# A change to a kernel

A Trainium2 kernel in raw Bass. Each change is traced through the code before it is run; then its result is given, and at the end why.

## The inputs

From the reference program:

~~~python
kernel_name = 'mk_rec_standalone_d1_rec_r8_a6f00c'
_drawn_inputs = setup_inputs
def setup_inputs(seed: int=0):
    np.random.seed(seed)
    _w = jnp.asarray
    def _rec_inputs():
        import jax
        import jax.numpy as jnp
        _rk = jax.random.key(seed)
        r_sequence_ids = jax.random.randint(jax.random.fold_in(_rk, 1), (1024, 200), 35, 109962, jnp.int32)
        return r_sequence_ids
    r_sequence_ids = _rec_inputs()
    def _L0_rec_setup():
        import jax, jax.numpy as jnp
        import numpy as np
        N_ITEMS = 12500
        HIDDEN = 512
        BATCH = 64
        SEQ = 200
        key = jax.random.key(seed)
        k1, k2, k3 = jax.random.split(key, 3)
        sequence_ids = jax.random.randint(k1, (BATCH, SEQ), 0, 13750, dtype=jnp.int64 if jax.config.jax_enable_x64 else jnp.int32)
        emb_table = jax.random.normal(k2, (N_ITEMS, HIDDEN), dtype=jnp.float32) * 0.02
        proj_w = jax.random.normal(k3, (HIDDEN, N_ITEMS), dtype=jnp.float32) * 0.02
        proj_b = jnp.zeros((N_ITEMS,), dtype=jnp.float32)
        return {'sequence_ids': sequence_ids, 'emb_table': emb_table, 'proj_w': proj_w, 'proj_b': proj_b}
    _L0_rec_all = _L0_rec_setup()
    _L0_rec_in = {k: v for k, v in _L0_rec_all.items() if k in ('emb_table', 'proj_w', 'proj_b')}
    del _L0_rec_all
    return {'r_sequence_ids': r_sequence_ids, 'L0_rec_emb_table': _L0_rec_in['emb_table'], 'L0_rec_proj_w': _L0_rec_in['proj_w'], 'L0_rec_proj_b': _L0_rec_in['proj_b']}
def setup_inputs(seed=0):
    import zlib
    import numpy as np
    out = dict(_drawn_inputs(seed))
    spreads = {'L0_rec_proj_b': (0.0, 0.1)}
    factors = {'L0_rec_emb_table': 2.918, 'L0_rec_proj_w': 2.914}
    for name, (base, spread) in spreads.items():
        noise = np.random.default_rng([zlib.crc32(name.encode()), seed]).standard_normal(out[name].shape)
        drawn = base * np.exp(spread * noise) if base else spread * noise
        out[name] = jnp.asarray(drawn.astype(out[name].dtype))
    for name, factor in factors.items():
        out[name] = (out[name] * factor).astype(out[name].dtype)
    return out
~~~

## The kernel

This version passes the check below. Parts that the changes do not touch are left out, as marked.

~~~python
import concourse.bass as bass
from concourse import mybir
from contextlib import ExitStack
def mean_embedding_projection(nc, ids, table, proj, bias, out, FAST=26,
                              JOIN=(0, 10, 14, 17, 20, 22, 24, 26)):
    F32, F32R, BF16 = mybir.dt.float32, mybir.dt.float32r, mybir.dt.bfloat16
    I32, U32 = mybir.dt.int32, mybir.dt.uint32
    ALU, ACT, AX = mybir.AluOpType, mybir.ActivationFunctionType, mybir.AxisListType
    P = 128
    USERS, SEQ = ids.shape
    ITEMS, HID = table.shape
    TILES = USERS // P
    K = HID // P
    TOP = 8
    BW = 500
    NB = ITEMS // BW
    BACK = 1
    TURNS = TOP // BACK
    ROUNDS = 5
    SORTED = ROUNDS * TOP
    REST = SORTED - FAST
    REST_AT = 18
    LISTED = -(-FAST // TOP) * TOP
    RAW, SPLIT, BIAS, ROWS, PLACED, BANKS = 2, 5, 4, 12, 2, 6
    CH = 2
    ON_PE, DIAGS = 1, 4
    EARLY_TILES = 4
    PART_AT = (0, 32, 64)
    BIAS_ROWS = PART_AT[-1] + NB
    COLS = FAST * TILES
    GROUP, STAGE = 2, 6
    AGAIN = LISTED - FAST
    MORE = -(-(SEQ - FAST) // TOP)
    KEY_OPS = 4
    SORT_OPS = KEY_OPS + 2 * ROUNDS
    SORT_FIRST, SORT_AHEAD = 4, 2
    SORT_NEXT, SELECT_NEXT = (3, 7, 11, 15, 19), 23
    TURN_AHEAD, MEAN_AHEAD, REST_AHEAD, SUM_AHEAD = 1, 3, 3, 3
    RAW_AT, PARTS_AT = 2, 3
    VALUES, PLACE, TOTALS, BEFORE = P, P + REST, 2 * P, 2 * P + 2 * TILES
# ... lines 41 to 44 left out
    LOADS = start[-1] + NB
# ... lines 46 to 52 left out
    units = [(q, first + m) for q, first, n in steps for m in range(n)]
    UNITS = len(units)
# ... lines 55 to 57 left out
    joined = [min(r for r, (_, x) in enumerate(units) if x == t) for t in range(TILES)]
# ... lines 59 to 63 left out
    EARLY = joined[EARLY_TILES]
    assert all(not r < EARLY < r + n for r, _, _, n in stores)
    late = sorted({q for q, _ in units[EARLY:]})
    late_first = [min(r for r, (x, _) in enumerate(units) if x == q and r >= EARLY) for q in late]
    late_last = [max(r for r, (x, _) in enumerate(units) if x == q) for q in late]
    def column_due(c):
        t, j = divmod(c, FAST)
        begin, end = joined[t - 1] - MEAN_AHEAD + 1 if t > 1 else 0, joined[t] - SUM_AHEAD
        return begin + (end - begin) * j // (FAST - 1)
    split_due = [None] * SPLIT + [min(last_unit[q - SPLIT] + 1, first_unit[q] - 1) for q in range(SPLIT, LOADS)]
    w_view = proj.rearrange("(k p) n -> p k n", p=P)
    out_view = out.rearrange("(m p) n -> p m n", p=P)
# ... lines 76 to 78 left out
    with ctx:
        def sb(name, shape, dt):
            return ctx.enter_context(nc.sbuf_tensor(name, shape, dt))
        def sem(name):
            return ctx.enter_context(nc.semaphore(name))
# ... lines 84 to 87 left out
        index = sb("index", [P, TILES, SORTED], U32)
# ... lines 89 to 101 left out
        before = sb("before", [P, TILES], F32)
# ... lines 103 to 109 left out
        mask = sb("mask", [P, TILES, FAST], F32)
        diag = sb("diag", [P, DIAGS, P], F32)
        pick = sb("pick", [BIAS_ROWS, NB], BF16)
        placed = sb("placed", [P, PLACED, P], F32)
# ... lines 114 to 117 left out
        rest_rows = sb("rest_rows", [P, HID], F32)
        rest_mean = sb("rest_mean", [P, HID], F32)
        rows = sb("rows", [P, ROWS, HID], F32)
        mean = sb("mean", [P, HID], F32)
        ident = sb("ident", [P, P], F32)
        mean_hi = sb("mean_hi", [P, TILES, K * P], F32R)
        mean_lo = sb("mean_lo", [P, TILES, K * P], F32R)
        fb_key = sb("fb_key", [P, SEQ + AGAIN], F32)
        fb_top = sb("fb_top", [P, TOP], F32)
        fb_index = sb("fb_index", [P, TOP], U32)
        fb_rows = sb("fb_rows", [P, BACK, HID], F32)
        w_raw = sb("w_raw", [P, RAW, K, BW], F32)
        w_hi = sb("w_hi", [P, SPLIT, K, BW], F32R)
        w_lo = sb("w_lo", [P, SPLIT, K, BW], F32R)
        bias_sb = sb("bias_sb", [P, BIAS, BW], F32)
        stage = sb("stage", [P, STAGE, GROUP, BW], F32)
        slot_row = diag[:, 0].bitcast(I32)
        start_area = stage[:].rearrange("p g m n -> p (g m n)")
        valid = start_area[:, 0:TILES * SEQ].rearrange("p (t s) -> p t s", t=TILES)
        over = start_area[:, TILES * SEQ:TILES * (SEQ + MORE)].rearrange("p (t r) -> p t r", t=TILES)
        bias_raw = bias_sb[0:BIAS_ROWS, RAW_AT]
        bias_parts = bias_sb[0:BIAS_ROWS, PARTS_AT].bitcast(BF16)[:, 0:BW]
        acc = ctx.enter_context(nc.psum_tensor("acc", [P, BANKS, 512], F32))
        turned = ctx.enter_context(nc.psum_tensor("turned", [P, K * P], F32))
        sums = ctx.enter_context(nc.psum_tensor("sums", [P, HID], F32))
# ... lines 143 to 158 left out
        s_rest = sem("rests_summed")
# ... lines 160 to 165 left out
        s_added = sem("columns_added_by_tensor")
        s_summed = sem("columns_summed")
        s_cleared = sem("sums_cleared")
        s_mean = sem("means_ready")
# ... lines 170 to 174 left out
        s_fb_rows = sem("branch_rows_gathered")
        s_pool_passed = sem("pool_passed")
        s_dve_passed = sem("dve_passed")
        s_raw = [sem(f"w_loaded{i}") for i in range(RAW)]
        s_bias = [sem(f"bias_loaded{i}") for i in range(BIAS)]
        s_w_hi = sem("w_hi_ready")
        s_w_lo = sem("w_lo_ready")
# ... lines 182 to 185 left out
        s_diag = sem("diagonals_ready")
# ... lines 187 to 192 left out
        block = ctx.enter_context(nc.Block())
        def further(engine, t):
            return engine.value_load(need[0:1, t + TILES:t + TILES + 1], min_val=0, max_val=MORE)
        def further_before(engine, t):
            return engine.value_load(need[0:1, t:t + 1], min_val=0, max_val=MORE * TILES)
        def wait_moved(engine, n):
            if n <= EARLY:
                engine.wait_ge(s_moved_early, n)
            else:
                engine.wait_ge(s_moved, n - EARLY)
        def wait_used(engine, n):
            if n <= FAST * ON_PE:
                engine.wait_ge(s_added, n)
            else:
                engine.wait_ge(s_summed, n - FAST * ON_PE)
        @block.sync
        def _(sp):
            def load_w(q):
                if q >= RAW:
                    sp.wait_ge(s_w_lo, q - RAW + 1)
                sp.dma_start(w_raw[:, q % RAW], w_view[:, :, bass.ts(q % NB, BW)]).then_inc(s_raw[q % RAW], 16)
            def load_bias(i):
                if i == PARTS_AT:
                    sp.wait_ge(s_product, EARLY)
                elif i >= BIAS:
                    sp.wait_ge(s_moved, late_last[i - BIAS] + 1 - EARLY)
                sp.dma_start(bias_sb[:, i % BIAS], bias_view[late[i] % NB:late[i] % NB + 1].to_broadcast([P, BW])).then_inc(
                    s_bias[i % BIAS], 16)
            def store(g):
                r, q, first, n = stores[g]
                wait_moved(sp, r + n)
                sp.dma_start(out_view[:, first:first + n, bass.ts(q % NB, BW)],
                             stage[:, g % STAGE, 0:n]).then_inc(s_stored[g % STAGE], 16)
            sp.dma_start(ids_sb[:, 0], ids_view[:, 0]).then_inc(s_ids0, 16)
            sp.dma_start(ids_sb[:, 1:], ids_view[:, 1:]).then_inc(s_ids, 16)
            for q in range(RAW):
                load_w(q)
            sp.wait_ge(s_bias_zero, 1)
            for at in PART_AT:
                sp.dma_start(bias_raw[at:at + NB], bias_view).then_inc(s_bias_raw, 16)
            for q in range(RAW, SPLIT + RAW):
                load_w(q)
            sp.wait_ge(s_bias_parts, 3)
            for r in range(UNITS):
                for g in range(len(stores)):
                    if stores[g][0] + stores[g][3] - 1 == r:
                        store(g)
                for q in range(SPLIT + RAW, LOADS):
                    if split_due[q - RAW] == r:
                        load_w(q)
                for i in range(len(late)):
                    if r == (joined[EARLY_TILES - 1] if i < PARTS_AT else EARLY if i == PARTS_AT else late_last[i - BIAS]):
                        load_bias(i)
            for i in range(STAGE):
                sp.wait_ge(s_stored[i], 16 * len(range(i, len(stores), STAGE)))
        @block.gpsimd
        def _(pool):
            def alone():
                pool.sem_inc(s_pool_passed, 1)
            pool.memset(ident[:], 0.0).then_inc(s_ident, 1)
            pool.wait_ge(s_ident, 1)
            pool.affine_select(out=ident[:], in_=ident[:], compare_op=ALU.not_equal, fill=1.0, base=0,
                               pattern=[[-1, P]], channel_multiplier=1).then_inc(s_ident, 1)
            pool.iota(limit[:], pattern=[[TOP, MORE]], base=FAST, channel_multiplier=0).then_inc(s_ident, 1)
            pool.iota(slot_row, pattern=[[1, P]], base=0, channel_multiplier=0).then_inc(s_ident, 1)
            pool.iota(slot_col[:], pattern=[[1, 1]], base=0, channel_multiplier=1).then_inc(s_ident, 1)
            pool.memset(ones_b[:], 1.0).then_inc(s_ident, 1)
            pool.wait_ge(s_ident, 6)
            pool.affine_select(out=earlier[:], in_=ones_b[:], compare_op=ALU.is_ge, fill=0.0, base=-1,
                               pattern=[[1, P]], channel_multiplier=-1).then_inc(s_ident, 1)
            def gather(dst, column):
                return pool.indirect_dma_start(
                    out=dst, out_offset=None, in_=table,
                    in_offset=bass.IndirectOffsetOnAxis(ap=column, axis=0),
                    bounds_check=ITEMS - 1, oob_is_err=False)
            for t in range(TILES):
                for j in range(FAST):
                    c = FAST * t + j
                    if j == REST_AT:
                        pool.wait_ge(s_rest_index, t + 1)
                        if t:
                            pool.wait_ge(s_rest, t)
                        else:
                            pool.wait_ge(s_rest_zeroed, 1)
                        alone()
                        gather(rest_rows[:], rest_index[:, t:t + 1]).then_inc(s_rest_rows, 16)
                    if j % TOP == 0:
                        pool.wait_ge(s_index, ROUNDS * t + j // TOP + 1)
                    if c % CH == 0:
                        if c < ROWS:
                            pool.wait_ge(s_zeroed, c // CH + 1)
                        else:
                            wait_used(pool, c - ROWS + CH)
                        alone()
                    elif j % TOP == 0:
                        alone()
                    gather(rows[:, c % ROWS], index[:, t, j:j + 1]).then_inc(s_rows[c % ROWS], 16)
                pool.wait_ge(s_need, 1)
                rounds = further(pool, t)
                with pool.If(rounds > 0):
                    rounds_before = further_before(pool, t)
                    with pool.Fori(0, rounds) as r:
                        for turn in range(TURNS):
                            pool.wait_ge(s_fb_go, TURNS * (rounds_before + r) + (turn + 1))
                            alone()
                            for c in range(BACK):
                                gather(fb_rows[:, c], fb_index[:, BACK * turn + c:BACK * turn + c + 1]).then_inc(
                                    s_fb_rows, 16)
        @block.scalar
        def _(act):
            def clear(g):
                nc.scalar.activation(rows[:, CH * g:CH * (g + 1)].rearrange("p c d -> p (c d)"),
                                     zero[:, 0:1].to_broadcast([P, CH * HID]), ACT.Copy).then_inc(s_zeroed, 1)
            def diagonal(c):
                if c >= DIAGS:
                    act.wait_ge(s_added, c - DIAGS + 1)
                t, j = divmod(c, FAST)
                nc.scalar.activation(diag[:, c % DIAGS], ident[:], ACT.Copy, scale=mask[:, t, j:j + 1]).then_inc(s_diag, 1)
            def move_out(r):
                g = max(x for x in range(len(stores)) if stores[x][0] <= r)
                if r == stores[g][0] and g >= STAGE:
                    act.wait_ge(s_stored[g % STAGE], 16 * (g // STAGE))
                act.wait_ge(s_product, r + 1)
                nc.scalar.activation(stage[:, g % STAGE, r - stores[g][0]], acc[:, r % BANKS, 0:BW],
                                     ACT.Copy).then_inc(s_moved_early, 1)
            def w_high(q):
                if q >= SPLIT:
                    act.wait_ge(s_product, last_unit[q - SPLIT] + 1)
                act.wait_ge(s_raw[q % RAW], 16 * (q // RAW + 1))
                nc.scalar.activation(w_hi[:, q % SPLIT], w_raw[:, q % RAW], ACT.Copy).then_inc(s_w_hi, 1)
            def mean_high(t):
                act.wait_ge(s_turned, t + 1)
                nc.scalar.activation(mean_hi[:, t], turned[:], ACT.Copy).then_inc(s_mean_hi, 1)
            def place(t):
                act.wait_ge(s_rest_index, t + 1)
                nc.scalar.activation(placed[:, t % PLACED], turned[:, 0:P], ACT.Copy).then_inc(s_placed, 1)
            def rest_share(t):
                if t < ON_PE:
                    act.wait_ge(s_added, FAST * (t + 1))
                else:
                    act.wait_ge(s_rest, t + 1)
                nc.scalar.activation(rest_mean[:], turned[:], ACT.Copy,
                                     scale=inv_count[:, t:t + 1]).then_inc(s_rest_mean, 1)
            act.wait_ge(s_const, 1)
            for g in range(ROWS // CH):
                clear(g)
            nc.scalar.activation(rest_rows[:], zero[:, 0:1].to_broadcast([P, HID]), ACT.Copy).then_inc(s_rest_zeroed, 1)
            w_high(0)
            w_high(1)
            act.wait_ge(s_bias_raw, 16 * len(PART_AT))
            nc.scalar.activation(bias_parts, bias_raw, ACT.Copy).then_inc(s_bias_hi, 1)
            act.wait_ge(s_masks, 2)
            for c in range(DIAGS):
                diagonal(c)
            place(0)
            for c in range(DIAGS, FAST):
                diagonal(c)
                if c in (14, 18, 22):
                    w_high(2 + (c - 14) // 4)
            rest_share(0)
            mean_high(0)
            for r in range(UNITS):
                if r in joined[:-1]:
                    place(joined.index(r) + 1)
                if r + TURN_AHEAD in joined[1:]:
                    mean_high(joined.index(r + TURN_AHEAD))
                if r + REST_AHEAD in joined[1:]:
                    rest_share(joined.index(r + REST_AHEAD))
                for q in range(SPLIT, LOADS):
                    if split_due[q] == r:
                        w_high(q)
# ... lines 364 to 366 left out
        def _(dve):
            def alone():
                dve.sem_inc(s_dve_passed, 1)
            def keys(dst, t, step, at):
                dve.tensor_scalar(shift[:], ids_sb[:, t], 0.0, float(ITEMS), ALU.is_lt, ALU.mult).then_inc(step, 1)
                dve.wait_ge(step, at + 1)
                dve.tensor_tensor(dst, shift[:], ids_sb[:, t], ALU.add).then_inc(step, 1)
                dve.wait_ge(step, at + 2)
                dve.tensor_scalar(dst, dst, 0.0, -1.0, ALU.max, ALU.mult).then_inc(step, 1)
                dve.wait_ge(step, at + 3)
                dve.tensor_scalar(dst, dst, float(ITEMS), 0.0, ALU.add, ALU.max).then_inc(step, 1)
                dve.wait_ge(step, at + 4)
            def sort(t, r):
                at = SORT_OPS * t
                if r == 0:
                    keys(key[:], t, s_sort, at)
                eight = top[:, t, TOP * r:TOP * (r + 1)]
                dve.max(eight, key[:]).then_inc(s_sort, 1)
                dve.wait_ge(s_sort, at + KEY_OPS + 2 * r + 1)
                dve.tensor_scalar(index[:, t, TOP * r:TOP * (r + 1)], eight, -1.0, float(ITEMS),
                                  ALU.mult, ALU.add).then_inc(s_index, 1)
                dve.match_replace(key[:], eight, key[:], -1.0).then_inc(s_sort, 1)
                dve.wait_ge(s_sort, at + KEY_OPS + 2 * r + 2)
            def add_further(t):
                rounds = further(dve, t)
                with dve.If(rounds > 0):
                    rounds_before = further_before(dve, t)
                    keys(fb_key[:, 0:SEQ], t, s_fb[t], 0)
                    at = KEY_OPS
                    for r in range(LISTED // TOP):
                        dve.max(fb_top[:], fb_key[:, 0:SEQ]).then_inc(s_fb[t], 1)
                        dve.wait_ge(s_fb[t], at + 2 * r + 1)
                        dve.match_replace(fb_key[:, 0:SEQ], fb_top[:], fb_key[:, 0:SEQ], -1.0).then_inc(s_fb[t], 1)
                        dve.wait_ge(s_fb[t], at + 2 * r + 2)
                    at += 2 * (LISTED // TOP) + 1
                    dve.tensor_copy(fb_key[:, SEQ:], fb_top[:, TOP - AGAIN:]).then_inc(s_fb[t], 1)
                    dve.wait_ge(s_fb[t], at)
                    per_round = TOP + 2
                    with dve.Fori(0, rounds) as r:
                        step = per_round * r + at
                        dve.max(fb_top[:], fb_key[:]).then_inc(s_fb[t], 1)
                        dve.wait_ge(s_fb[t], step + 1)
                        alone()
                        dve.match_replace(fb_key[:], fb_top[:], fb_key[:], -1.0).then_inc(s_fb[t], 1)
                        dve.tensor_scalar(fb_index[:], fb_top[:], -1.0, float(ITEMS), ALU.mult, ALU.add)
                        for turn in range(TURNS):
                            dve.memset(fb_rows[:], 0.0).then_inc(s_fb_go, 1)
                            done = TURNS * (rounds_before + r) + (turn + 1)
                            dve.wait_ge(s_fb_rows, 16 * BACK * done)
                            for c in range(BACK):
                                dve.tensor_tensor(sums[:], sums[:], fb_rows[:, c], ALU.add).then_inc(s_fb[t], 1)
                                dve.wait_ge(s_fb[t], step + (2 + BACK * turn + c + 1))
                            alone()
            def add_column(c):
                t, j = divmod(c, FAST)
                dve.wait_ge(s_rows[c % ROWS], 16 * (c // ROWS + 1))
                if j == 0:
                    dve.wait_ge(s_mean, t)
                    dve.tensor_scalar(sums[:], rows[:, c % ROWS], mask[:, t, j:j + 1], None, ALU.mult).then_inc(s_summed, 1)
                else:
                    dve.wait_ge(s_summed, c - FAST * ON_PE)
                    dve.scalar_tensor_tensor(sums[:], rows[:, c % ROWS], mask[:, t, j:j + 1], sums[:], ALU.mult,
                                             ALU.add).then_inc(s_summed, 1)
            def choose(t):
                if t:
                    dve.wait_ge(s_listed, t)
                dve.tensor_scalar(select[:], slots[:], through[:, t:t + 1], None, ALU.is_lt).then_inc(s_select, 1)
                dve.wait_ge(s_select, 2 * t + 1)
                dve.scalar_tensor_tensor(select[:], slots[:], before[:, t:t + 1], select[:], ALU.is_ge,
                                         ALU.mult).then_inc(s_select, 1)
            def fill_slots(t):
                dve.wait_ge(s_listed, t + 1)
                dve.tensor_scalar(rank[:], turned[:, PLACE:PLACE + 1], -1.0, own_slot[:], ALU.mult, ALU.add).then_inc(s_slot, 1)
                dve.wait_ge(s_slot, 3 * t + 1)
                dve.scalar_tensor_tensor(chosen[:], slots[:, 0:REST], rank[:], turned[:, VALUES:VALUES + REST],
                                         ALU.is_equal, ALU.mult).then_inc(s_slot, 1)
                dve.wait_ge(s_slot, 3 * t + 2)
                dve.tensor_reduce(value[:], chosen[:], AX.X, ALU.add).then_inc(s_slot, 1)
                dve.wait_ge(s_slot, 3 * t + 3)
                dve.tensor_scalar(rest_index[:, t:t + 1], value[:], -1.0, float(ITEMS),
                                  ALU.mult, ALU.add).then_inc(s_rest_index, 1)
            def mean_of(t):
                if t >= ON_PE:
                    dve.wait_ge(s_summed, FAST * (t + 1 - ON_PE))
                else:
                    if t:
                        dve.wait_ge(s_mean, t)
                    dve.memset(sums[:], 0.0).then_inc(s_cleared, 1)
                    dve.wait_ge(s_cleared, t + 1)
                add_further(t)
                if t:
                    dve.wait_ge(s_turned, t)
                dve.wait_ge(s_rest_mean, t + 1)
                dve.scalar_tensor_tensor(mean[:], sums[:], inv_count[:, t:t + 1], rest_mean[:], ALU.mult,
                                         ALU.add).then_inc(s_mean, 1)
            def mean_low(t):
                dve.wait_ge(s_mean_hi, t + 1)
                dve.tensor_tensor(mean_lo[:, t], turned[:], mean_hi[:, t].bitcast(F32), ALU.subtract).then_inc(
                    s_mean_lo, 1)
            def w_low(q):
                dve.wait_ge(s_w_hi, q + 1)
                half = K // 2
                dve.tensor_tensor(w_lo[:, q % SPLIT, 0:half], w_raw[:, q % RAW, 0:half],
                                  w_hi[:, q % SPLIT, 0:half].bitcast(F32), ALU.subtract)
                dve.tensor_tensor(w_lo[:, q % SPLIT, half:], w_raw[:, q % RAW, half:],
                                  w_hi[:, q % SPLIT, half:].bitcast(F32), ALU.subtract).then_inc(s_w_lo, 1)
            def move_out(r):
                q, _ = units[r]
                g = max(x for x in range(len(stores)) if stores[x][0] <= r)
                i = late.index(q)
                if r == late_first[i]:
                    dve.wait_ge(s_bias[i % BIAS], 16 * (i // BIAS + 1))
                if r == stores[g][0] and g >= STAGE:
                    dve.wait_ge(s_stored[g % STAGE], 16 * (g // STAGE))
                dve.wait_ge(s_product, r + 1)
                dve.tensor_tensor(stage[:, g % STAGE, r - stores[g][0]], acc[:, r % BANKS, 0:BW],
                                  bias_sb[:, i % BIAS], ALU.add).then_inc(s_moved, 1)
# ... lines 484 to 489 left out
            dve.wait_ge(s_ids, 16)
            dve.tensor_scalar(valid, ids_sb[:], float(ITEMS), None, ALU.is_lt).then_inc(s_count, 1)
            dve.wait_ge(s_count, 1)
            dve.tensor_reduce(count[:], valid, AX.X, ALU.add).then_inc(s_count, 1)
            dve.wait_ge(s_count, 2)
            dve.tensor_scalar(many[:, 0:TILES], count[:], -float(FAST), 0.0, ALU.add, ALU.max).then_inc(s_count, 1)
            dve.tensor_scalar(many[:, TILES:], count[:], float(SORTED), None, ALU.is_gt).then_inc(s_count, 1)
            dve.tensor_scalar(count1[:], count[:], 1.0, None, ALU.max).then_inc(s_count, 1)
            dve.wait_ge(s_ident, 7)
            dve.tensor_tensor(over, count[:].rearrange("p (t o) -> p t o", o=1).to_broadcast([P, TILES, MORE]),
# ... lines 500 to 529 left out
            low, lowest = (slice(at, at + NB) for at in PART_AT[1:])
            dve.tensor_tensor(pick[:], ident[0:BIAS_ROWS, 0:NB], ident[0:BIAS_ROWS, low], ALU.add).then_inc(s_pick, 1)
            dve.wait_ge(s_pick, 1)
            dve.tensor_tensor(pick[:], pick[:], ident[0:BIAS_ROWS, lowest], ALU.add).then_inc(s_pick, 1)
            w_low(0)
            dve.wait_ge(s_bias_hi, 1)
# ... lines 536 to 552 left out
                sort(1, r)
            w_low(2)
            choose(1)
            for r in range(ROUNDS):
                sort(2, r)
            w_low(3)
            for r in range(ROUNDS):
                sort(3, r)
            mean_of(0)
            mean_low(0)
            fill_slots(1)
            w_low(4)
            for r in range(UNITS):
# ... lines 566 to 569 left out
                for q in range(SPLIT, LOADS):
                    if split_due[q] == r:
                        w_low(q)
                for c in range(FAST * ON_PE, COLS):
                    if column_due(c) == r:
                        add_column(c)
                        t, j = divmod(c, FAST)
                        if SORT_FIRST <= t + SORT_AHEAD < TILES and j in SORT_NEXT:
                            sort(t + SORT_AHEAD, SORT_NEXT.index(j))
                        if t + 1 < TILES and j == SELECT_NEXT:
                            choose(t + 1)
                if r + MEAN_AHEAD in joined[1:]:
                    mean_of(joined.index(r + MEAN_AHEAD))
                if r + TURN_AHEAD + 1 in joined[1:]:
                    mean_low(joined.index(r + TURN_AHEAD + 1))
        @block.tensor
        def _(pe):
            def turn(t):
                pe.wait_ge(s_mean, t + 1)
                if t:
                    pe.wait_ge(s_mean_lo, t)
                for k in range(K):
                    last = nc.tensor.transpose(turned[:, k * P:(k + 1) * P], mean[:, k * P:(k + 1) * P], ident[:])
                last.then_inc(s_turned, 1)
            def list_rest(t):
                pe.wait_ge(s_select, 2 * t + 2)
                if t:
                    pe.wait_ge(s_mean_lo, t)
                nc.tensor.transpose(turned[:, 0:P], select[:], ident[:])
                nc.tensor.matmul(turned[:, VALUES:VALUES + REST], select[:], top[:, t, FAST:SORTED], start=True, stop=True)
                nc.tensor.matmul(turned[:, PLACE:PLACE + 1], select[:], before[:, t:t + 1],
                                 start=True, stop=True).then_inc(s_listed, 1)
            def sum_rest(t, start, stop):
                pe.wait_ge(s_placed, t + 1)
                pe.wait_ge(s_rest_rows, 16 * (t + 1))
                nc.tensor.matmul(turned[:], placed[:, t % PLACED], rest_rows[:], start=start, stop=stop).then_inc(s_rest, 1)
            def sum_column(c):
                t, j = divmod(c, FAST)
                if j == 0:
                    pe.wait_ge(s_placed, t + 1)
                if j == FAST - 1:
                    sum_rest(t, False, False)
                pe.wait_ge(s_rows[c % ROWS], 16 * (c // ROWS + 1))
                pe.wait_ge(s_diag, c + 1)
                nc.tensor.matmul(turned[:], diag[:, c % DIAGS], rows[:, c % ROWS], start=j == 0, stop=j == FAST - 1).then_inc(s_added, 1)
            pe.wait_ge(s_count, 6)
            pe.wait_ge(s_const, 2)
            pe.wait_ge(s_ident, 7)
            nc.tensor.matmul(turned[:, TOTALS:TOTALS + 2 * TILES], ones_b[:], many[:], start=True, stop=True).then_inc(s_totals, 1)
            nc.tensor.matmul(overs[0:1, 0:TILES * MORE], ones[:], start_area[:, TILES * SEQ:TILES * (SEQ + MORE)],
                             start=True, stop=True).then_inc(s_overs, 1)
            pe.wait_ge(s_count, 10)
            nc.tensor.matmul(turned[:, BEFORE:BEFORE + TILES], earlier[:], rest[:], start=True, stop=True).then_inc(s_before, 1)
            pe.wait_ge(s_count, 14)
            list_rest(0)
            for c in range(FAST):
                sum_column(c)
            turn(0)
            pe.wait_ge(s_bias_parts, 3)
            pe.wait_ge(s_pick, 2)
            for r in range(UNITS):
                q, t = units[r]
                if r + REST_AHEAD in joined[ON_PE:]:
                    sum_rest(joined.index(r + REST_AHEAD), True, True)
                if r + TURN_AHEAD in joined[1:]:
                    turn(joined.index(r + TURN_AHEAD))
                if r == joined[t]:
                    pe.wait_ge(s_mean_lo, t + 1)
                    if t + 1 < TILES:
                        list_rest(t + 1)
                if r == first_unit[q]:
                    pe.wait_ge(s_w_lo, q + 1)
                if r >= BANKS:
                    wait_moved(pe, r - BANKS + 1)
                bank = acc[:, r % BANKS, 0:BW]
                for k in range(K):
# ... lines 646 to 654 left out
_INS = ["r_sequence_ids", "L0_rec_emb_table", "L0_rec_proj_w", "L0_rec_proj_b"]
def kernel(**inputs):
# ... lines 657 to 662 left out
    for name in _INS:
        a = _np.ascontiguousarray(inputs[name])
        arrays[f"in_{name}_dram"] = a
        args.append(nc.dram_tensor(f"in_{name}_dram", a.shape, _mybir.dt.from_np(a.dtype), kind="ExternalInput").ap())
    shape = (arrays["in_r_sequence_ids_dram"].shape[0], arrays["in_L0_rec_proj_w_dram"].shape[1])
    args.append(nc.dram_tensor("out_0_dram", shape, _mybir.dt.float32, kind="ExternalOutput").ap())
# ... lines 669 to 672 left out
~~~

## The check

Each version is built for the chip and then run in the instruction-level simulator with its race detector on. The run must end, and the outputs must be finite and agree with the reference within bounds. A version can fail by a data race, a semaphore race, a deadlock, NaN or inf, wrong values, a read of memory that it has not written, or a refusal by the build. The simulator fills memory that was never written with NaN and refuses most reads of bytes that still belong to an earlier tile. The race detector takes semaphore waits and drains, with what follows from them, as order. Queue order serves between TensorE's matmuls and transposes, except in the row-tile case below; on another engine it does not order a compute instruction's write after an earlier compute instruction's read, whatever the distance. It also counts as data races, when nothing orders them, two engines on one PSUM bank and 32-partition quadrant, reads included; two matmuls from different row tiles of one tiling mode into one bank and quadrant; and two Pool instructions in which different Q7 cores both read or both write the same 16 partitions, the cores being counted from each operand's start partition. A wait on an engine's compute instruction covers its earlier compute instructions. Most reads of SBUF or PSUM bytes last written under another tensor's name are refused, padding included.

## Change 1, to the kernel above

~~~diff
--- before.py
+++ after.py
@@ -19,11 +19,12 @@
     ROUNDS = 5
     SORTED = ROUNDS * TOP
     REST = SORTED - FAST
-    REST_AT = 18
+    REST_AT = 14
     LISTED = -(-FAST // TOP) * TOP
     RAW, SPLIT, BIAS, ROWS, PLACED, BANKS = 2, 5, 4, 12, 2, 6
     CH = 2
-    ON_PE, DIAGS = 1, 4
+    ON_PE, DIAGS = (FAST, 10, 6), 4
+    RAW_MORE, MORE_LOADS = 2, 16
     EARLY_TILES = 4
     PART_AT = (0, 32, 64)
     BIAS_ROWS = PART_AT[-1] + NB
@@ -33,8 +34,7 @@
     MORE = -(-(SEQ - FAST) // TOP)
     KEY_OPS = 4
     SORT_OPS = KEY_OPS + 2 * ROUNDS
-    SORT_FIRST, SORT_AHEAD = 4, 2
-    SORT_NEXT, SELECT_NEXT = (3, 7, 11, 15, 19), 23
+    SORT_NEXT, SELECT_NEXT = (1, 5, 9, 13, 17), 19
     TURN_AHEAD, MEAN_AHEAD, REST_AHEAD, SUM_AHEAD = 1, 3, 3, 3
     RAW_AT, PARTS_AT = 2, 3
     VALUES, PLACE, TOTALS, BEFORE = P, P + REST, 2 * P, 2 * P + 2 * TILES
@@ -66,10 +66,19 @@
     late = sorted({q for q, _ in units[EARLY:]})
     late_first = [min(r for r, (x, _) in enumerate(units) if x == q and r >= EARLY) for q in late]
     late_last = [max(r for r, (x, _) in enumerate(units) if x == q) for q in late]
+    by_pe = [t < len(ON_PE) and j >= FAST - ON_PE[t] for t in range(TILES) for j in range(FAST)]
+    nth = [sum(by_pe[x] == by_pe[c] for x in range(c)) for c in range(COLS)]
+    assert all(n % CH == 0 for n in ON_PE)
     def column_due(c):
         t, j = divmod(c, FAST)
-        begin, end = joined[t - 1] - MEAN_AHEAD + 1 if t > 1 else 0, joined[t] - SUM_AHEAD
-        return begin + (end - begin) * j // (FAST - 1)
+        if by_pe[c]:
+            return joined[t] - 2 - (FAST - 1 - j) // 3
+        begin, end = joined[t - 1] - 2 if t > 1 else 0, joined[t] - SUM_AHEAD
+        return begin + (end - begin) * j // (FAST - 1 - (ON_PE[t] if t < len(ON_PE) else 0))
+    raw_slot = [q % (RAW + RAW_MORE) if q < MORE_LOADS else q % RAW for q in range(LOADS)]
+    raw_turn = [sum(raw_slot[x] == raw_slot[q] for x in range(q + 1)) for q in range(LOADS)]
+    raw_last = [max((x for x in range(q) if raw_slot[x] == raw_slot[q]), default=None) for q in range(LOADS)]
+    assert MORE_LOADS < JOIN[TILES // 2]
     split_due = [None] * SPLIT + [min(last_unit[q - SPLIT] + 1, first_unit[q] - 1) for q in range(SPLIT, LOADS)]
     w_view = proj.rearrange("(k p) n -> p k n", p=P)
     out_view = out.rearrange("(m p) n -> p m n", p=P)
@@ -120,6 +129,12 @@
         rows = sb("rows", [P, ROWS, HID], F32)
         mean = sb("mean", [P, HID], F32)
         ident = sb("ident", [P, P], F32)
+        with ExitStack() as over_means:
+            raw_more = []
+            for part in ("hi", "lo"):
+                over_means.enter_context(nc.sbuf_tensor(f"before_raw_{part}", [P, TILES // 2, K * P], F32))
+                raw_more.append(over_means.enter_context(nc.sbuf_tensor(f"raw_at_{part}", [P, K, BW], F32)))
+                over_means.enter_context(nc.sbuf_tensor(f"behind_raw_{part}", [P, TILES // 2 * K * P - K * BW], F32))
         mean_hi = sb("mean_hi", [P, TILES, K * P], F32R)
         mean_lo = sb("mean_lo", [P, TILES, K * P], F32R)
         fb_key = sb("fb_key", [P, SEQ + AGAIN], F32)
@@ -127,11 +142,17 @@
         fb_index = sb("fb_index", [P, TOP], U32)
         fb_rows = sb("fb_rows", [P, BACK, HID], F32)
         w_raw = sb("w_raw", [P, RAW, K, BW], F32)
+        with ExitStack() as over_halves:
+            last_halves = []
+            for part in ("hi", "lo"):
+                over_halves.enter_context(nc.sbuf_tensor(f"before_diags_{part}", [P, SPLIT - 1, K, BW], F32))
+                last_halves.append(over_halves.enter_context(nc.sbuf_tensor(f"diags_at_{part}", [P, K * BW], F32)))
         w_hi = sb("w_hi", [P, SPLIT, K, BW], F32R)
         w_lo = sb("w_lo", [P, SPLIT, K, BW], F32R)
         bias_sb = sb("bias_sb", [P, BIAS, BW], F32)
         stage = sb("stage", [P, STAGE, GROUP, BW], F32)
         slot_row = diag[:, 0].bitcast(I32)
+        first_diags = [half[:, P * i:P * (i + 1)] for half in last_halves for i in range(K * BW // P)]
         start_area = stage[:].rearrange("p g m n -> p (g m n)")
         valid = start_area[:, 0:TILES * SEQ].rearrange("p (t s) -> p t s", t=TILES)
         over = start_area[:, TILES * SEQ:TILES * (SEQ + MORE)].rearrange("p (t r) -> p t r", t=TILES)
@@ -175,7 +196,7 @@
         s_fb_rows = sem("branch_rows_gathered")
         s_pool_passed = sem("pool_passed")
         s_dve_passed = sem("dve_passed")
-        s_raw = [sem(f"w_loaded{i}") for i in range(RAW)]
+        s_raw = [sem(f"w_loaded{i}") for i in range(RAW + RAW_MORE)]
         s_bias = [sem(f"bias_loaded{i}") for i in range(BIAS)]
         s_w_hi = sem("w_hi_ready")
         s_w_lo = sem("w_lo_ready")
@@ -200,17 +221,18 @@
                 engine.wait_ge(s_moved_early, n)
             else:
                 engine.wait_ge(s_moved, n - EARLY)
-        def wait_used(engine, n):
-            if n <= FAST * ON_PE:
-                engine.wait_ge(s_added, n)
-            else:
-                engine.wait_ge(s_summed, n - FAST * ON_PE)
+        def wait_used(engine, c):
+            engine.wait_ge(s_added if by_pe[c] else s_summed, nth[c] + 1)
+        def raw(q):
+            return w_raw[:, raw_slot[q]] if raw_slot[q] < RAW else raw_more[raw_slot[q] - RAW][:]
+        def diagonal_of(c):
+            return first_diags[c] if c < FAST else diag[:, nth[c] % DIAGS]
         @block.sync
         def _(sp):
             def load_w(q):
-                if q >= RAW:
-                    sp.wait_ge(s_w_lo, q - RAW + 1)
-                sp.dma_start(w_raw[:, q % RAW], w_view[:, :, bass.ts(q % NB, BW)]).then_inc(s_raw[q % RAW], 16)
+                if raw_last[q] is not None:
+                    sp.wait_ge(s_w_lo, raw_last[q] + 1)
+                sp.dma_start(raw(q), w_view[:, :, bass.ts(q % NB, BW)]).then_inc(s_raw[raw_slot[q]], 16)
             def load_bias(i):
                 if i == PARTS_AT:
                     sp.wait_ge(s_product, EARLY)
@@ -230,15 +252,16 @@
             sp.wait_ge(s_bias_zero, 1)
             for at in PART_AT:
                 sp.dma_start(bias_raw[at:at + NB], bias_view).then_inc(s_bias_raw, 16)
-            for q in range(RAW, SPLIT + RAW):
+            first_loads = [q for q in range(LOADS) if raw_last[q] is None or raw_last[q] < SPLIT]
+            for q in first_loads[RAW:]:
                 load_w(q)
             sp.wait_ge(s_bias_parts, 3)
             for r in range(UNITS):
                 for g in range(len(stores)):
                     if stores[g][0] + stores[g][3] - 1 == r:
                         store(g)
-                for q in range(SPLIT + RAW, LOADS):
-                    if split_due[q - RAW] == r:
+                for q in range(len(first_loads), LOADS):
+                    if split_due[raw_last[q]] == r:
                         load_w(q)
                 for i in range(len(late)):
                     if r == (joined[EARLY_TILES - 1] if i < PARTS_AT else EARLY if i == PARTS_AT else late_last[i - BIAS]):
@@ -282,7 +305,7 @@
                         if c < ROWS:
                             pool.wait_ge(s_zeroed, c // CH + 1)
                         else:
-                            wait_used(pool, c - ROWS + CH)
+                            wait_used(pool, c - ROWS + CH - 1)
                         alone()
                     elif j % TOP == 0:
                         alone()
@@ -304,10 +327,10 @@
                 nc.scalar.activation(rows[:, CH * g:CH * (g + 1)].rearrange("p c d -> p (c d)"),
                                      zero[:, 0:1].to_broadcast([P, CH * HID]), ACT.Copy).then_inc(s_zeroed, 1)
             def diagonal(c):
-                if c >= DIAGS:
-                    act.wait_ge(s_added, c - DIAGS + 1)
+                if c >= FAST + DIAGS:
+                    act.wait_ge(s_added, nth[c] - DIAGS + 1)
                 t, j = divmod(c, FAST)
-                nc.scalar.activation(diag[:, c % DIAGS], ident[:], ACT.Copy, scale=mask[:, t, j:j + 1]).then_inc(s_diag, 1)
+                nc.scalar.activation(diagonal_of(c), ident[:], ACT.Copy, scale=mask[:, t, j:j + 1]).then_inc(s_diag, 1)
             def move_out(r):
                 g = max(x for x in range(len(stores)) if stores[x][0] <= r)
                 if r == stores[g][0] and g >= STAGE:
@@ -318,19 +341,22 @@
             def w_high(q):
                 if q >= SPLIT:
                     act.wait_ge(s_product, last_unit[q - SPLIT] + 1)
-                act.wait_ge(s_raw[q % RAW], 16 * (q // RAW + 1))
-                nc.scalar.activation(w_hi[:, q % SPLIT], w_raw[:, q % RAW], ACT.Copy).then_inc(s_w_hi, 1)
+                if q == SPLIT - 1:
+                    act.wait_ge(s_added, FAST)
+                act.wait_ge(s_raw[raw_slot[q]], 16 * raw_turn[q])
+                nc.scalar.activation(w_hi[:, q % SPLIT], raw(q), ACT.Copy).then_inc(s_w_hi, 1)
             def mean_high(t):
                 act.wait_ge(s_turned, t + 1)
+                if t == TILES // 2:
+                    act.wait_ge(s_w_lo, MORE_LOADS)
                 nc.scalar.activation(mean_hi[:, t], turned[:], ACT.Copy).then_inc(s_mean_hi, 1)
             def place(t):
                 act.wait_ge(s_rest_index, t + 1)
                 nc.scalar.activation(placed[:, t % PLACED], turned[:, 0:P], ACT.Copy).then_inc(s_placed, 1)
             def rest_share(t):
-                if t < ON_PE:
-                    act.wait_ge(s_added, FAST * (t + 1))
-                else:
-                    act.wait_ge(s_rest, t + 1)
+                if t < len(ON_PE):
+                    act.wait_ge(s_added, sum(ON_PE[0:t + 1]))
+                act.wait_ge(s_rest, t + 1)
                 nc.scalar.activation(rest_mean[:], turned[:], ACT.Copy,
                                      scale=inv_count[:, t:t + 1]).then_inc(s_rest_mean, 1)
             act.wait_ge(s_const, 1)
@@ -342,22 +368,27 @@
             act.wait_ge(s_bias_raw, 16 * len(PART_AT))
             nc.scalar.activation(bias_parts, bias_raw, ACT.Copy).then_inc(s_bias_hi, 1)
             act.wait_ge(s_masks, 2)
-            for c in range(DIAGS):
+            for c in range(8):
                 diagonal(c)
             place(0)
-            for c in range(DIAGS, FAST):
+            for c in range(8, FAST):
                 diagonal(c)
-                if c in (14, 18, 22):
-                    w_high(2 + (c - 14) // 4)
+            w_high(2)
+            w_high(3)
             rest_share(0)
             mean_high(0)
+            w_high(4)
             for r in range(UNITS):
                 if r in joined[:-1]:
                     place(joined.index(r) + 1)
                 if r + TURN_AHEAD in joined[1:]:
                     mean_high(joined.index(r + TURN_AHEAD))
-                if r + REST_AHEAD in joined[1:]:
-                    rest_share(joined.index(r + REST_AHEAD))
+                for t in range(1, TILES):
+                    if r + (2 if t < len(ON_PE) else REST_AHEAD) == joined[t]:
+                        rest_share(t)
+                for c in range(FAST, COLS):
+                    if by_pe[c] and column_due(c) == r + 1:
+                        diagonal(c)
                 for q in range(SPLIT, LOADS):
                     if split_due[q] == r:
                         w_high(q)
@@ -424,7 +455,7 @@
                     dve.wait_ge(s_mean, t)
                     dve.tensor_scalar(sums[:], rows[:, c % ROWS], mask[:, t, j:j + 1], None, ALU.mult).then_inc(s_summed, 1)
                 else:
-                    dve.wait_ge(s_summed, c - FAST * ON_PE)
+                    dve.wait_ge(s_summed, nth[c])
                     dve.scalar_tensor_tensor(sums[:], rows[:, c % ROWS], mask[:, t, j:j + 1], sums[:], ALU.mult,
                                              ALU.add).then_inc(s_summed, 1)
             def choose(t):
@@ -445,15 +476,14 @@
                 dve.wait_ge(s_slot, 3 * t + 3)
                 dve.tensor_scalar(rest_index[:, t:t + 1], value[:], -1.0, float(ITEMS),
                                   ALU.mult, ALU.add).then_inc(s_rest_index, 1)
+            def sum_further(t):
+                if t:
+                    dve.wait_ge(s_summed, nth[FAST * (t + 1) - 1 - (ON_PE[t] if t < len(ON_PE) else 0)] + 1)
+                else:
+                    dve.memset(sums[:], 0.0).then_inc(s_cleared, 1)
+                    dve.wait_ge(s_cleared, 1)
+                add_further(t)
             def mean_of(t):
-                if t >= ON_PE:
-                    dve.wait_ge(s_summed, FAST * (t + 1 - ON_PE))
-                else:
-                    if t:
-                        dve.wait_ge(s_mean, t)
-                    dve.memset(sums[:], 0.0).then_inc(s_cleared, 1)
-                    dve.wait_ge(s_cleared, t + 1)
-                add_further(t)
                 if t:
                     dve.wait_ge(s_turned, t)
                 dve.wait_ge(s_rest_mean, t + 1)
@@ -466,9 +496,9 @@
             def w_low(q):
                 dve.wait_ge(s_w_hi, q + 1)
                 half = K // 2
-                dve.tensor_tensor(w_lo[:, q % SPLIT, 0:half], w_raw[:, q % RAW, 0:half],
+                dve.tensor_tensor(w_lo[:, q % SPLIT, 0:half], raw(q)[:, 0:half],
                                   w_hi[:, q % SPLIT, 0:half].bitcast(F32), ALU.subtract)
-                dve.tensor_tensor(w_lo[:, q % SPLIT, half:], w_raw[:, q % RAW, half:],
+                dve.tensor_tensor(w_lo[:, q % SPLIT, half:], raw(q)[:, half:],
                                   w_hi[:, q % SPLIT, half:].bitcast(F32), ALU.subtract).then_inc(s_w_lo, 1)
             def move_out(r):
                 q, _ = units[r]
@@ -553,11 +583,10 @@
                 sort(1, r)
             w_low(2)
             choose(1)
+            w_low(3)
             for r in range(ROUNDS):
                 sort(2, r)
-            w_low(3)
-            for r in range(ROUNDS):
-                sort(3, r)
+            sum_further(0)
             mean_of(0)
             mean_low(0)
             fill_slots(1)
@@ -570,16 +599,19 @@
                 for q in range(SPLIT, LOADS):
                     if split_due[q] == r:
                         w_low(q)
-                for c in range(FAST * ON_PE, COLS):
-                    if column_due(c) == r:
+                for c in range(FAST, COLS):
+                    if not by_pe[c] and column_due(c) == r:
                         add_column(c)
                         t, j = divmod(c, FAST)
-                        if SORT_FIRST <= t + SORT_AHEAD < TILES and j in SORT_NEXT:
-                            sort(t + SORT_AHEAD, SORT_NEXT.index(j))
-                        if t + 1 < TILES and j == SELECT_NEXT:
+                        if 1 < t and t + 1 < TILES and j in SORT_NEXT:
+                            sort(t + 1, SORT_NEXT.index(j))
+                        if t + 1 < TILES and j == (SELECT_NEXT if t > 1 else 15):
                             choose(t + 1)
-                if r + MEAN_AHEAD in joined[1:]:
-                    mean_of(joined.index(r + MEAN_AHEAD))
+                for t in range(1, TILES):
+                    if r + MEAN_AHEAD == joined[t]:
+                        sum_further(t)
+                    if r + (2 if t < len(ON_PE) else MEAN_AHEAD) == joined[t]:
+                        mean_of(t)
                 if r + TURN_AHEAD + 1 in joined[1:]:
                     mean_low(joined.index(r + TURN_AHEAD + 1))
         @block.tensor
@@ -599,19 +631,19 @@
                 nc.tensor.matmul(turned[:, VALUES:VALUES + REST], select[:], top[:, t, FAST:SORTED], start=True, stop=True)
                 nc.tensor.matmul(turned[:, PLACE:PLACE + 1], select[:], before[:, t:t + 1],
                                  start=True, stop=True).then_inc(s_listed, 1)
-            def sum_rest(t, start, stop):
+            def sum_rest(t):
                 pe.wait_ge(s_placed, t + 1)
                 pe.wait_ge(s_rest_rows, 16 * (t + 1))
-                nc.tensor.matmul(turned[:], placed[:, t % PLACED], rest_rows[:], start=start, stop=stop).then_inc(s_rest, 1)
+                nc.tensor.matmul(turned[:], placed[:, t % PLACED], rest_rows[:], start=t > 0,
+                                 stop=not 0 < t < len(ON_PE)).then_inc(s_rest, 1)
             def sum_column(c):
                 t, j = divmod(c, FAST)
                 if j == 0:
                     pe.wait_ge(s_placed, t + 1)
-                if j == FAST - 1:
-                    sum_rest(t, False, False)
                 pe.wait_ge(s_rows[c % ROWS], 16 * (c // ROWS + 1))
-                pe.wait_ge(s_diag, c + 1)
-                nc.tensor.matmul(turned[:], diag[:, c % DIAGS], rows[:, c % ROWS], start=j == 0, stop=j == FAST - 1).then_inc(s_added, 1)
+                pe.wait_ge(s_diag, nth[c] + 1)
+                nc.tensor.matmul(turned[:], diagonal_of(c), rows[:, c % ROWS], start=j == 0,
+                                 stop=t > 0 and j == FAST - 1).then_inc(s_added, 1)
             pe.wait_ge(s_count, 6)
             pe.wait_ge(s_const, 2)
             pe.wait_ge(s_ident, 7)
@@ -624,15 +656,20 @@
             list_rest(0)
             for c in range(FAST):
                 sum_column(c)
+            sum_rest(0)
             turn(0)
             pe.wait_ge(s_bias_parts, 3)
             pe.wait_ge(s_pick, 2)
             for r in range(UNITS):
-                q, t = units[r]
-                if r + REST_AHEAD in joined[ON_PE:]:
-                    sum_rest(joined.index(r + REST_AHEAD), True, True)
+                for t in range(1, TILES):
+                    if r == (column_due(FAST * (t + 1) - ON_PE[t]) if t < len(ON_PE) else joined[t] - REST_AHEAD):
+                        sum_rest(t)
+                for c in range(FAST, COLS):
+                    if by_pe[c] and column_due(c) == r:
+                        sum_column(c)
                 if r + TURN_AHEAD in joined[1:]:
                     turn(joined.index(r + TURN_AHEAD))
+                q, t = units[r]
                 if r == joined[t]:
                     pe.wait_ge(s_mean_lo, t + 1)
                     if t + 1 < TILES:
~~~

### Trace

1. The diff, in order.
- Constants: `REST_AT` 14, `ON_PE=(26,10,6)`, `RAW_MORE`/`MORE_LOADS`, new sort and select columns.
- Schedule: `by_pe`, `nth`, `column_due`, `raw_slot`, `raw_turn`, `raw_last`.
- SBUF: `raw_more` over the second halves of `mean_hi`/`mean_lo`; `first_diags` over slot 4 of `w_hi`/`w_lo`.
- Semaphores: `s_raw` grows to four; `wait_used` takes a column.
- Sync: `load_w` waits by `raw_last`, and `first_loads` is new.
- Pool: the reuse wait names column `c - ROWS + CH - 1`.
- Scalar: `diagonal`, `w_high`, `mean_high`, `rest_share` and the order of issue.
- Vector: the `add_column` count; `sum_further` split from `mean_of`; `w_low` operands; preamble and loop order.
- Tensor: `sum_rest`, `sum_column` and their places in the loop.

2. Counts. TILES is 8 and COLS is 208. Tile 0 is all TensorE, `nth` 0..25. Tile 1 has j 0..15 on DVE (`nth` 0..15) and j 16..25 on TensorE (`nth` 26..35). Tile 2 has j 0..19 on DVE (16..35) and j 20..25 on TensorE (36..41). Tile 3 starts at DVE 36. The increments of `s_summed` and `s_added` follow these numbers, so `wait_ge(s_summed, nth[c])` in `add_column` is exact.

3. Can a gather overwrite a used row? At c=12 the pool waits for column 1, `s_added >= 2`; slots 0 and 1 are free. At c=42 it waits for column 31, DVE `nth` 5, `s_summed >= 6`; slots 6 and 7 last held columns 30 and 31. At c=54 it waits for column 43, `s_added >= 28`. Every pair is of one kind, since `assert all(n % CH == 0 for n in ON_PE)` and FAST is even. Closed.

4. Raw loads. q=0..15 use slots q%4, later ones q%2. `raw_last[4]=0`, so q=4 waits `s_w_lo >= 1`. q=16 goes to slot 0, last used by 12, and waits 13. `first_loads` is q=0..8, as `raw_last[8]=4` and `raw_last[9]=5`. `raw_turn[4]` is 2, hence a wait for 32 on `s_raw[0]`. These agree.

5. Aliased bytes. Half of `mean_hi` is 4*512=2048 words; the raw area is 2000 with 48 behind it, so the two groups match `mean_hi` and `mean_lo`. `raw_more` is written by DMA and read under its own name. `mean_high(4)` waits `s_w_lo >= 16`, after every reader of those areas; `mean_low(4)` waits on `s_mean_hi`. For diagonals, 15 fit in each half, 30 in all against 26 needed. `w_high(4)` has `act.wait_ge(s_added, FAST)`, and `w_low(4)` follows `s_w_hi >= 5`. Closed.

6. Later diagonals: c=42 has `nth` 26, slot 2, and waits `s_added >= 23`; PE waits `s_diag >= 27`. The ring of four reuses slot 2 at `nth` 30 with `s_added >= 27`. Closed.

7. Does the preamble close a cycle? ACT issues diagonals 0..7, then `place(0)`, which PE's column 0 needs; the remaining diagonals need no PE progress. PE adds 26 columns, then `sum_rest(0)` gives `s_rest` 1. `rest_share(0)` waits for 26 and 1, `mean_of(0)` follows, then `turn(0)` and `mean_high(0)`. DVE's `w_low(2)` and `w_low(3)` need ACT's `w_high(2)` and `w_high(3)`, which come after the diagonals. `choose(1)` needs `s_listed` 1, from PE's early `list_rest(0)`. No cycle. After `mean_of(0)`, `s_mean` is 1.

8. PSUM `turned` for tile 1. `sum_rest(1)` opens with `start=t > 0` at joined[1]-5, after `s_placed >= 2`, which follows `fill_slots(1)`. PE columns 42..51 then accumulate with start False onto the bits set over the whole bank. The Trainium skill's page "PSUM — Partial Sum Buffer" says a matmul without `first_mm` adds where the bit is set. `rest_share(1)` waits for `s_added >= 36` and `s_rest >= 2`, so the sum is complete and no later write is in flight before `turn(1)` waits on `s_mean >= 2`. Closed.

9. Tile 1 on DVE. `add_column(26)` is due at 0 and waits `s_mean >= 1`, already met. The last, column 41, is due at joined[1]-3. In that same trip the code after the columns runs `sum_further(1)`, which waits `s_summed >= 16`. That value is met by column 41.

10. Is `mean_of(1)` issued before tile 2's first column? The new begin is `joined[t - 1] - 2 if t > 1`. For c=52, t=2 and j=0, so `column_due(52)` = joined[1]-2 exactly. The new condition for the mean, `if r + (2 if t < len(ON_PE) else MEAN_AHEAD) == joined[t]`, puts `mean_of(1)` at r = joined[1]-2 too, the same trip.

Within that trip the loop `for c in range(FAST, COLS)` with `add_column(c)` stands above the loop that calls `mean_of(t)`. So DVE reaches `add_column(52)` first.

11. Its wait, for j == 0, is `dve.wait_ge(s_mean, t)` with t=2. `s_mean` is incremented in `mean_of` by `.then_inc(s_mean, 1)` and nowhere else in the printed lines. Before this point only `mean_of(0)` ran, so the value is 1. The second increment belongs to `mean_of(1)`, later in the same DVE stream. The engine waits at 2 and cannot reach it. In the code before, the mean was issued at joined[1]-3, one trip ahead of that column, so the wait was satisfied.

12. Can another line supply the increment? DVE loop lines 566 to 569 are left out and unchanged; in the passing code each mean came from the printed call, since an extra one would upset the `s_mean` count. The exact joined[1] is hidden too, but both expressions use it alike, so its value does not matter as long as it is at least 2. `JOIN` begins 0, 10, and tile 1's units cannot join earlier than that.

13. Effect elsewhere: PE's `turn(1)` at joined[1]-1 waits `s_mean >= 2` and stops; ACT's `mean_high(1)` waits `s_turned >= 2`; sync and the pool run dry behind them. The same clash occurs for t=3, column 78 against `mean_of(2)`, while t=4 and later are safe with the mean three ahead.

14. The forecast: the aliased areas, the row ring and the PSUM sum are each closed by a printed wait. The self-wait of DVE at column 52 holds on every schedule, and nothing traced before it would fail first. The run is expected to stop in a deadlock.

Verdict before the run: it deadlocks (chance of passing: 3 in 100).

### Result

The version deadlocked.

~~~text
DeadlockException: Deadlock detected!
simulate(): machine quiescent with 7 timeline(s) still parked — deadlock:
  Core 0: DVE waits for an instruction of its own.
  The program has branches, so an instruction said to be still to come may never run.
  Core 0: DVE is stuck at I-3096 (TensorScalarPtr, kernel.py:456): means_ready (Sem136) is 1 and must be >= 2. DVE I-3115 (TensorScalarPtr, kernel.py:490) would add 1, but comes 11 instructions after this wait, on the same engine; 6 more instructions would add to it.
  Core 0: PL is stuck at I-942 (EventSemaphore, just before kernel.py:287): columns_summed (Sem134) is 16 and must be >= 18. DVE I-3096 (TensorScalarPtr, kernel.py:456) would add 1, but DVE is stuck at it; 149 more instructions would add to it.
  Core 0: SP is stuck at I-104 (DMACopy, kernel.py:246): banks_freed_early (Sem163) is 9 and must be >= 10. ACT I-2239 (Activation, kernel.py:339) would add 1, but comes 2 instructions after I-2236, where ACT is stuck; 41 more instructions would add to it.
  Core 0: PE is stuck at I-5553 (EventSemaphore, just before kernel.py:624): means_ready (Sem136) is 1 and must be >= 2. DVE I-3115 (TensorScalarPtr, kernel.py:490) would add 1, but comes 11 instructions after I-3096, where DVE is stuck; 6 more instructions would add to it.
  Core 0: ACT is stuck at I-2236 (Activation, kernel.py:352): means_turned (Sem137) is 1 and must be >= 2. PE I-5557 (Matmult, kernel.py:624) would add 1, but comes 4 instructions after I-5553, where PE is stuck; 6 more instructions would add to it.
~~~

## Trying a fix

Steps 10 and 11 found this: I-3096 is column 52, parked with `means_ready` at 1 of 2, and I-3115 is `mean_of(1)`, 11 instructions behind on DVE. Columns of tiles 2 and 3 must therefore begin one trip later, at `joined[t - 1] - 1`; later tiles keep their start.

~~~diff
--- before.py
+++ after.py
@@ -74,5 +74,5 @@
         if by_pe[c]:
             return joined[t] - 2 - (FAST - 1 - j) // 3
-        begin, end = joined[t - 1] - 2 if t > 1 else 0, joined[t] - SUM_AHEAD
+        begin, end = joined[t - 1] - (1 if t <= len(ON_PE) else 2) if t > 1 else 0, joined[t] - SUM_AHEAD
         return begin + (end - begin) * j // (FAST - 1 - (ON_PE[t] if t < len(ON_PE) else 0))
     raw_slot = [q % (RAW + RAW_MORE) if q < MORE_LOADS else q % RAW for q in range(LOADS)]
~~~

Column 52 now follows `mean_of(1)` by one trip, and column 78 follows `mean_of(2)`; tiles 4 to 7 still start one trip after a mean issued three ahead. The last Vector column stays at `joined[t] - 3`, so `sum_further` keeps its place and every count in `nth` is unchanged. The risk is a fault beyond the old stop, in left-out lines or in the reused areas, though the printed waits appear to cover these. Chance of passing: 85 in 100.

The patched version passed the check.

The message shows the fault at the start of tile 2, and the printed lines give the same fault at tile 3. The pass shows that moving both starts removes it and that the check finds nothing further behind the stop; the patched version was not run on a chip. The patch cures it: `wait_ge(s_mean, t)` stays and its increment is now issued first. The Vector columns of tiles 2 and 3 have one trip less to spread over. Issuing the mean above the column within the shared trip is another place.

## Why change 1 failed

The rule, that an engine cannot pass a wait which only its own later instruction satisfies, is shown by the message. Before the change the mean was issued three trips ahead of the join and the first column of the next tile two ahead, so the same wait was met. The Trainium skill's page "Debugging Trainium Hangs" lists unsatisfiable waits as a cause, and its PSUM page calls the VectorE queue strict FIFO, so a chip would hang too (not run).

The trace in hindsight. The forecast was right, and steps 10 and 11 decided it and hold. The message bears out the stalls of PE and ACT in step 13 and the 16 on `s_summed` in step 9. Step 12 rested on left-out lines for other increments of `s_mean` and for joined[1]; the message settles the first, naming a later DVE instruction as the next to add. The second clash of step 13, column 78 against `mean_of(2)`, was never reached; the patched version lacks it too, since its new start also covers tile 3. The passing run supports the row ring, the aliased areas and the PSUM sum in the simulator only.

To carry over. When a change moves an instruction or a wait to another loop trip, compute the trips of the increment and of each wait on its semaphore on the same engine. Where no other engine can supply the count, the increment must be issued in an earlier trip than the wait or, if both land in one trip, above it in the loop body.
